# A change to a kernel

A Trainium2 kernel in raw Bass. Each change is traced through the code before it is run; then its result is given, and at the end why.

## The inputs

From the reference program:

~~~python
kernel_name = 'mk_metaformer_d2_conv_nchw96_b774d8'
~~~

The reference program's inputs, by name, type and shape:

~~~text
x: float32 [16, 96, 96, 96]
L0_conv_w_mask: float32 [512, 96]
L0_conv_w_i1: float32 [288, 105]
L0_conv_b_i1: float32 [288]
L0_conv_w_i2: float32 [96, 288]
L0_conv_b_i2: float32 [96]
L0_conv_w_l1: float32 [144, 96]
L0_conv_b_l1: float32 [144]
L0_conv_w_l2: float32 [288, 144]
L0_conv_b_l2: float32 [288]
L0_conv_w_conv: float32 [96, 32]
L0_ffn_W1: float32 [384, 96]
L0_ffn_b1: float32 [384]
L0_ffn_W2: float32 [96, 384]
L0_ffn_b2: float32 [96]
L1_ffn_W1: float32 [384, 96]
L1_ffn_b1: float32 [384]
L1_ffn_W2: float32 [96, 384]
L1_ffn_b2: float32 [96]
~~~

## The kernel

This version passes the check below. Parts that the changes do not touch are left out, as marked.

~~~python
from contextlib import ExitStack
from itertools import chain
import numpy as np
import concourse.bass as bass
from concourse import mybir
from concourse.alu_op_type import AluOpType as ALU
F32, BF16, F16 = mybir.dt.float32, mybir.dt.bfloat16, mybir.dt.float16
F8, U16, U32 = mybir.dt.float8e5, mybir.dt.uint16, mybir.dt.uint32
ACT = mybir.ActivationFunctionType
AX = mybir.AxisListType
P = 128
K = 3
J = K * K
PC = 32
PR = P // PC
SLOTS = 8
C = 96
V = 512
HID = 384
HC = HID // P
D1 = C + J
M1 = 3
LH = 72
G = 3
GW = J // G * P
XA = 5
YA = 5
UNITS = G + HC * G + 2
TO_E5M2 = float(2 ** 31)
SHIFTS = [(dv, dh) for dv in (0, -1, 1) for dh in (0, -1, 1)]
CROSS = [(dv, dh) for dv in (-1, 1) for dh in (0, -1, 1)]
WINDOW_PARTS = len(SHIFTS) + len(CROSS)
WIN_TURN = 4
PARTS = dict(fs=4, f1=3, f2=2, f3=1, back=0, tail=-1, root2=-2, columns=-10, pre=-11, rear=-12, rtail=-13)
RING = 16
XT = 4
ROOT_SEED = float(0x5F3759DF)
LRN_POLY = np.polynomial.Chebyshev.interpolate(
    lambda w: (2.0 + w) ** -0.75, 6, domain=[0, 25e-4 * C]).convert(kind=np.polynomial.Polynomial).coef
def score_bank(j):
    return (j if j < WIN_TURN else j + 1) % 2
class Chain:
    def __init__(self, eng, sem, per):
        self.eng, self.sem, self.per = eng, sem, per
    def begin(self, rounds):
        self.base, self.done = (rounds * self.per if self.per else 0), 0
    def add(self, *made):
        for ins in made:
            ins.then_inc(self.sem, 1)
        self.done += len(made)
        assert self.per is None or self.done <= self.per
    def wait(self):
        if not isinstance(self.base, int) or self.base + self.done > 0:
            self.eng.wait_ge(self.sem, self.base + self.done)
    def link(self, *made):
        self.add(*made)
        self.wait()
def wait_past(eng, sem, value):
    if not isinstance(value, int) or value > 0:
        eng.wait_ge(sem, value)
def hold(eng, passed):
    eng.sem_inc(passed, 1)
def landed(tile, p):
    return tile * 8 + (16 - 8 * p)
def build(nc, x_tok, x_chan, wm_in, wi1_in, wi2_in, wl1_in, wl2_in, wconv_in, bmlp_in, ffn_in, shift_in,
          ident_in, iota_in, row_in, table, out):
    NT = x_tok.shape[0]
    NI = NT // SLOTS
    ctx = ExitStack()
    with ctx:
        def sb(name, shape, dt=F32):
            return ctx.enter_context(nc.sbuf_tensor(name, shape, dt))
        def sem(name):
            return ctx.enter_context(nc.semaphore(name))
# ... lines 75 to 81 left out
        wsum = sb("wsum", [P, 4, V // P])
        wcT = sb("wcT", [P, V])
        wi1 = sb("wi1", [D1, M1 * C])
        wi2 = sb("wi2", [C, M1, C])
# ... lines 86 to 105 left out
        xt = sb("xt", [P, XT, J, C])
        xc = [sb(f"xc_{i}", [P, J, P]) for i in range(2)]
        mx = [sb(f"mx_{i}", [P, J]) for i in range(2)]
        st3 = sb("st3", [P, 3, J, 6])
# ... lines 110 to 168 left out
        banks = ctx.enter_context(nc.psum_tensor("banks", [P, 8, 512], F32))
        ps_score = [banks[:, i, :] for i in range(2)]
        ps_a, ps_b = banks[:, 2, :], banks[:, 3, :]
        ffn0, ffn1 = Ffn("ffn0", 0, 4), Ffn("ffn1", 1, 6)
        w_loaded, consts = sem("weights_loaded"), sem("constants_set")
# ... lines 174 to 193 left out
        z3_made, h1_ready, conv_made = sem("z3_made"), sem("h1_ready"), sem("conv_made")
        x1_ready = sem("x1_ready")
        x2_ready = sem("x2_ready")
        lrn_pool, lrn_chain = sem("lrn_pool_chain"), sem("lrn_vector_chain")
        win9_ready, box_made, box_ready = sem("window_parts_ready"), sem("box_made"), sem("box_ready")
# ... lines 199 to 201 left out
        x4_stored = [sem(f"x4_stored_{i}") for i in range(2)]
        passed = {e: sem(f"waits_passed_by_{e}") for e in ("sync", "tensor", "scalar", "vector", "pool")}
        zeroed, rows_filled = sem("zeroed"), sem("rows_filled")
        block = ctx.enter_context(nc.Block())
        class Step:
            def __init__(self, n, slot, like=None):
                k = n * SLOTS + slot
                known = n * SLOTS + slot if isinstance(k, int) else like
                tile = lambda part: k + PARTS[part] if 0 <= known + PARTS[part] < NT else None
                self.fs, self.f1, self.f2, self.f3 = tile("fs"), tile("f1"), tile("f2"), tile("f3")
                self.back, self.tail = tile("back"), tile("tail")
                self.root2, self.columns = tile("root2"), tile("columns")
# ... lines 214 to 217 left out
                self.stats = k + 4 if any(0 <= known + PARTS[x] < NT for x in ("fs", "f3", "tail")) else None
                self.moments = k + 3 if any(0 <= known + PARTS[x] < NT for x in ("f1", "back", "root2")) else None
                self.windows = n - 1 if known % SLOTS == 1 and self.root2 is not None else None
                self.lrn = n - 1 if known % SLOTS == 2 and 0 <= known - 1 + PARTS["root2"] < NT else None
                self.root2_image = n - (0 if known % SLOTS >= 2 else 1)
                self.root2_slot, self.columns_slot = ((known + PARTS[x]) % SLOTS for x in ("root2", "columns"))
                self.columns_image = n - (1 if known % SLOTS >= 2 else 2)
        def steps(eng, body):
            for slot in range(-PARTS["fs"], 0):
                body(Step(0, slot))
            for n in range(min(2, NI)):
                for slot in range(SLOTS):
                    body(Step(n, slot))
            if NI > 3:
                with eng.Fori(2, NI - 1) as n:
                    for slot in range(SLOTS):
                        body(Step(n, slot, 2 * SLOTS + slot))
            if NI > 2:
                for slot in range(SLOTS):
                    body(Step(NI - 1, slot))
            for k in range(NT, NT - PARTS["rtail"]):
                body(Step(*divmod(k, SLOTS)))
        def at(buf, index):
            if isinstance(index, int):
                return buf[:, index]
            s = buf[:, bass.ds(index, 1)]
            return s.rearrange("p s j c -> p (s j) c") if len(buf.shape) == 4 else s.rearrange("p s j -> p (s j)")
        @block.sync
        def _(sp):
            loads = [(ident[:], ident_in), (iota[:], iota_in), (row_base[:], row_in),
                     (wm[:], wm_in.rearrange("(q p) c -> p q c", p=P)),
                     (wi1[:], wi1_in), (wi2[:], wi2_in), (wl1[:], wl1_in), (wl2[:], wl2_in),
                     (wconv[:], wconv_in), (bmlp[:], bmlp_in), (shift[:], shift_in),
                     (w1raw[:], ffn_in["w1"]), (w2raw[:], ffn_in["w2"]), (b1raw[:], ffn_in["b1"]),
                     (b2raw[:], ffn_in["b2"])]
            for dst, src in loads:
                sp.dma_start(dst, src).then_inc(w_loaded, 16)
            def load_pixels(t, p):
                wait_past(sp, score_ready, (t - 1) * J)
                hold(sp, passed["sync"])
                sp.dma_start(xc[p][0:C], x_chan[t] if isinstance(t, int) else
                             x_chan[bass.ds(t, 1)].rearrange("k c j p -> (k c) j p")).then_inc(xc_loaded[p], 16)
            def load_tokens(t, p):
                wait_past(sp, x1_ready, t - XT + 1)
                hold(sp, passed["sync"])
                wait_past(sp, stats_ready, t - 1)
                hold(sp, passed["sync"])
                sp.dma_start(at(xt, t & XT - 1), x_tok[t] if isinstance(t, int) else
                             x_tok[bass.ds(t, 1)].rearrange("k p j c -> (k p) j c")).then_inc(xt_loaded[p], 16)
            sp.wait_ge(table_ready, 1)
            sp.dma_start(table.rearrange("(q p) c -> p q c", p=P), wtab[:]).then_inc(table_stored, 16)
            def body(k):
                if k.fs is not None:
                    load_tokens(k.fs, k.p)
                    load_pixels(k.fs, k.p)
                if k.rtail is not None:
                    sp.wait_ge(x4_ready, k.rtail + 1)
                    hold(sp, passed["sync"])
                    sp.dma_start(out[k.rtail] if isinstance(k.rtail, int) else
                                 out[bass.ds(k.rtail, 1)].rearrange("k p j c -> (k p) j c"),
                                 x4[k.q][:]).then_inc(x4_stored[k.q], 16)
            steps(sp, body)
            for stored in x4_stored:
                sp.wait_ge(stored, 8 * NT + 16)
        @block.tensor
        def _(pe):
            pe.wait_ge(w_loaded, 16 * 15)
            pe.wait_ge(table_ready, 1)
            for q in range(V // P):
                pe.transpose(banks[0:C, 0, q * P:(q + 1) * P], wtab[:, q, C:2 * C], ident[:, :])
            for q in range(2):
                n = LH + q
                for j in range(J):
                    bank = 1 + q * 2 + j // 5
                    last = pe.matmul(banks[0:n, bank, j % 5 * C:(j % 5 + 1) * C], wl2[:, j, q * LH:q * LH + n],
                                     wconv[:, :], start=True, stop=True)
            last.then_inc(w_pe, 1)
            pe.wait_ge(w_act, 1)
            def fill(ffn, tile, first, units):
                for u in range(first, first + units):
                    pe.wait_ge(ffn.taken, tile * UNITS + u + 1)
                    bank = banks[:, ffn.bank + u % 2, :]
                    if u < G:
                        if u == 0:
                            pe.wait_ge(ffn.x8_ready, tile + 1)
                        hold(pe, passed["tensor"])
                        for i in range(J // G):
                            last = pe.matmul(bank[0:C, i * P:(i + 1) * P], ffn.x8[:, u * G + i, :],
                                             ident_b[:, :], start=True, stop=True)
                    elif u < G + HC * G:
                        c, g = divmod(u - G, G)
                        if c == 0:
                            pe.wait_ge(ffn.taken, tile * UNITS + 2 + g + 1)
                        last = pe.matmul(bank[:, 0:GW], w1q[:, ffn.layer, c * P:(c + 1) * P],
                                         ffn.xT[:, g * GW:(g + 1) * GW], start=True, stop=True)
                    else:
                        j0, j1 = (0, YA) if u == UNITS - 2 else (YA, J)
                        if j0 == 0:
                            pe.wait_ge(ffn.hid_ready, (tile + 1) * HC)
                        for j in range(j0, j1):
                            for c in range(HC):
                                last = pe.matmul(bank[:, (j - j0) * C:(j - j0 + 1) * C],
                                                 ffn.hid[:, c, j * P:(j + 1) * P], w2q[:, ffn.layer, c, :],
                                                 start=(c == 0), stop=(c == HC - 1))
                    last.then_inc(ffn.filled, 1)
            def score(f1, f2, p, j0, j1):
                if j0 == 0:
                    pe.wait_ge(xc_loaded[p], landed(f1, p))
                for j in range(j0, j1):
                    pe.wait_ge(score_taken, f1 * J + j + (2 if j == WIN_TURN else 1))
                    if j == WIN_TURN + 1 and f2 is not None:
                        pe.wait_ge(vidx_ready, f2 + 1)
                    last = pe.matmul(ps_score[score_bank(j)], xc[p][:, j, :], wcT[:, :], start=True, stop=True)
                    last.then_inc(score_ready, 1)
            def win_turn(f2, p):
                pe.wait_ge(win_loaded, (f2 + 1) * 16)
                wait_past(pe, winT_ready, f2)
                pe.transpose(ps_a[0:C, 0:P], win[p][:, :], ident[:, :]).then_inc(win_turned, 1)
            def win_scores(f1, f2):
                pe.wait_ge(winT_ready, f2 + 1)
                pe.wait_ge(score_taken, NT * J + 2 if f1 is None else f1 * J + WIN_TURN + 1)
                pe.matmul(ps_score[0], winT[:, :], wcT[:, :], start=True, stop=True).then_inc(win_scored, 1)
            def mlp_turn(f3):
                pe.wait_ge(inp_ready, f3 + 1)
                wait_past(pe, x1_ready, f3)
                pe.transpose(ps_a[0:D1, 0:P], inp[:, :], ident[:, :]).then_inc(inp_turned, 1)
            def mlp_in(f3):
                pe.wait_ge(inpT_ready, f3 + 1)
                for c in range(M1):
                    last = pe.matmul(ps_b[0:C, c * P:(c + 1) * P], wi1[:, c * C:(c + 1) * C], inpT[:, :],
                                     start=True, stop=True)
                last.then_inc(z1_made, 1)
            def mlp_mid(f3):
                pe.wait_ge(h_ready, f3 + 1)
                for c in range(M1):
                    last = pe.matmul(ps_a[0:C, 0:P], wi2[:, c, :], h[:, c, :], start=(c == 0), stop=(c == M1 - 1))
                last.then_inc(z2_made, 1)
            def mlp_last(f3):
                pe.wait_ge(vcs_ready, f3 + 1)
                for q in range(2):
                    last = pe.matmul(ps_b[0:LH, q * P:(q + 1) * P], wl1[:, q * LH:(q + 1) * LH], vcs[:, :],
                                     start=True, stop=True)
                last.then_inc(z3_made, 1)
            def conv(f3):
                pe.wait_ge(h1_ready, f3 + 1)
                for bank, j0, j1 in ((ps_a, 0, YA), (ps_b, YA, J)):
                    for q in range(2):
                        last = pe.matmul(bank[:, 0:(j1 - j0) * C], h1[:, q, :],
                                         wc[:, q, j0 * C:j1 * C], start=(q == 0), stop=(q == 1))
                last.then_inc(conv_made, 1)
            def window_sums(k, first, end):
                if k.windows is None:
                    return
                if first == 0:
                    pe.wait_ge(win9_ready, k.windows + 1)
                    pe.wait_ge(x1_ready, NT if k.f3 is None else k.f3 + 1)
                box = ps_b[:, 0:SLOTS * J]
                n_col = (SLOTS - 1) * J
                for i in range(first, end):
                    if i < len(SHIFTS):
                        last = pe.matmul(box, shift[:, i, :], win9[:, i, :], start=(i == 0), stop=False)
                    else:
                        dv, dh = CROSS[i - len(SHIFTS)]
                        to, of = (J, 0) if dv < 0 else (0, J)
                        last = pe.matmul(box[:, to:to + n_col], shift[:, i, :],
                                         win9[:, SHIFTS.index((dv, dh)), of:of + n_col], start=False,
                                         stop=(i == WINDOW_PARTS - 1))
                if end == WINDOW_PARTS:
                    last.then_inc(box_made, 1)
            def body(k):
                def scores(j0, j1):
                    if k.f1 is not None:
                        score(k.f1, k.f2, k.q, j0, j1)
                def hidden_units(ffn, tile, first, units):
                    if tile is not None:
                        fill(ffn, tile, G + first, units)
                scores(0, 2)
                if k.tail is not None:
                    fill(ffn0, k.tail, G + HC * G, 2)
                if k.f3 is not None:
                    mlp_turn(k.f3)
                if k.rear is not None:
                    fill(ffn1, k.rear, 0, G)
                if k.lrn is not None:
                    pe.wait_ge(box_ready, k.lrn + 1)
                    hold(pe, passed["tensor"])
                if k.f3 is not None:
                    mlp_in(k.f3)
                if k.f2 is not None:
                    win_turn(k.f2, k.q)
                scores(2, 3)
                hidden_units(ffn1, k.rear, 0, 2)
                scores(3, WIN_TURN)
                if k.f3 is not None:
                    if k.f2 is not None:
                        pe.wait_ge(winT_ready, k.f2 + 1)
                    mlp_mid(k.f3)
                hidden_units(ffn1, k.rear, 2, 2)
                if k.f3 is not None:
                    mlp_last(k.f3)
                if k.f2 is not None:
                    win_scores(k.f1, k.f2)
                hidden_units(ffn1, k.rear, 4, 2)
                scores(WIN_TURN, 5)
                hidden_units(ffn1, k.rear, 6, 3)
                if k.f3 is not None:
                    conv(k.f3)
                scores(5, 6)
                scores(6, 7)
                if k.back is not None:
                    fill(ffn0, k.back, 0, G)
                hidden_units(ffn0, k.back, 0, 2)
                scores(7, 8)
                hidden_units(ffn0, k.back, 2, 2)
                window_sums(k, 0, 5)
                scores(8, J)
                hidden_units(ffn0, k.back, 4, 2)
                window_sums(k, 5, 10)
                hidden_units(ffn0, k.back, 6, 3)
                if k.rear is not None:
                    fill(ffn1, k.rear, G + HC * G, 2)
                window_sums(k, 10, WINDOW_PARTS)
            steps(pe, body)
        @block.scalar
        def _(act):
            def copy(dst, src):
                return nc.scalar.activation(dst, src, ACT.Copy)
            nc.scalar.sem_inc(ffn0.taken, 2)
            nc.scalar.sem_inc(ffn1.taken, 2)
            act.wait_ge(w_pe, 1)
            act.wait_ge(rows_filled, 1)
            copy(wcT[0:C, :], banks[0:C, 0, :])
            for q in range(2):
                copy(wc[0:LH + q, q, 0:5 * C], banks[0:LH + q, 1 + 2 * q, 0:5 * C])
                last = copy(wc[0:LH + q, q, 5 * C:J * C], banks[0:LH + q, 2 + 2 * q, 0:4 * C])
            last.then_inc(w_act, 1)
            def take(ffn, tile, first, units):
                for u in range(first, first + units):
                    act.wait_ge(ffn.filled, tile * UNITS + u + 1)
                    bank = banks[:, ffn.bank + u % 2, :]
                    if u < G:
                        last = copy(ffn.xT[0:C, u * GW:(u + 1) * GW], bank[0:C, 0:GW])
                    elif u < G + HC * G:
                        c, g = divmod(u - G, G)
                        last = copy(ffn.hid[:, c, g * GW:(g + 1) * GW], bank[:, 0:GW])
                    else:
                        j0, j1 = (0, YA) if u == UNITS - 2 else (YA, J)
                        if j0 == 0:
                            act.wait_ge(ffn.f_ready, tile + 1)
                        last = copy(ffn.y[:, j0:j1, :].rearrange("p j c -> p (j c)"), bank[:, 0:(j1 - j0) * C])
                    last.then_inc(ffn.taken, 1)
            def norm(ffn, x, scale_c, bias_c, j0=0, j1=J):
                hold(act, passed["scalar"])
                for j in range(j0, j1):
                    last = nc.scalar.activation(ffn.x8[:, j, :], x[:, j, :], ACT.Identity, bias=bias_c[:, j:j + 1],
                                                scale=scale_c[:, j:j + 1], saturate=False)
                if j1 == J:
                    last.then_inc(ffn.x8_ready, 1)
            def lrn_pixels(k, j0, j1):
                if k.pre is None:
                    return
                if j0 == 0:
                    act.wait_ge(cols_ready, k.pre + 1)
                    wait_past(act, x4_ready, k.pre - XT + 1)
                    hold(act, passed["scalar"])
                for j in range(j0, j1):
                    last = nc.scalar.activation(x3[:, k.pre3, j, :], at(x2, k.pre & RING - 1)[:, j, :],
                                                ACT.Identity, bias=cols[k.q][:, 1, j:j + 1],
                                                scale=cols[k.q][:, 0, j:j + 1])
                if j1 == XA:
                    last.then_inc(x3_ready, 1)
            def norm1(k, j0, j1):
                if k.pre is None:
                    return
                if j0 == 0:
                    act.wait_ge(x3_ready, k.pre + 1)
                if j1 == J:
                    act.wait_ge(x3_rest_ready, k.pre + 1)
                norm(ffn1, x3[:, k.pre3], cols[k.q][:, 2, :], cols[k.q][:, 3, :], j0, j1)
            def body(k):
                def take_hidden(ffn, tile, first, units):
                    if tile is not None:
                        take(ffn, tile, G + first, units)
                if k.tail is not None:
                    take(ffn0, k.tail, G + HC * G, 2)
                lrn_pixels(k, 0, 1)
                if k.f3 is not None:
                    act.wait_ge(inp_turned, k.f3 + 1)
                    copy(inpT[:, :], ps_a[0:D1, 0:P]).then_inc(inpT_ready, 1)
                if k.rear is not None:
                    take(ffn1, k.rear, 0, G)
                lrn_pixels(k, 1, 2)
                if k.f3 is not None:
                    act.wait_ge(z1_made, k.f3 + 1)
                    for c in range(M1):
                        last = nc.scalar.activation(z1[:, c * P:(c + 1) * P], ps_b[0:C, c * P:(c + 1) * P],
                                                    ACT.Identity, bias=bmlp[:, c:c + 1])
                    last.then_inc(z1_ready, 1)
# ... lines 516 to 526 left out
                if k.f3 is not None:
                    act.wait_ge(z3_made, k.f3 + 1)
                    for q in range(2):
                        last = nc.scalar.activation(h1[0:LH, q, :], ps_b[0:LH, q * P:(q + 1) * P], ACT.Relu,
                                                    bias=bmlp[0:LH, M1 + 1 + q:M1 + 2 + q])
                    last.then_inc(h1_ready, 1)
# ... lines 533 to 535 left out
                if k.back is not None:
                    act.wait_ge(root_ready, k.moments + 1)
                    act.wait_ge(x1_ready, k.back + 1)
                    norm(ffn0, x1[k.p], roots[k.p][:, 0, :], nb1)
                norm1(k, 0, 3)
# ... lines 541 to 551 left out
        def _(dve):
# ... lines 553 to 560 left out
            nc.vector.memset(wc[:], 0.0)
            for operand in (*xc, wcT, winT, w1q, ffn0.xT, ffn1.xT):
                last = nc.vector.memset(operand[C:P], 0.0)
            last.then_inc(rows_filled, 1)
# ... lines 565 to 621 left out
            MOMENTS = 7
            mc = Chain(dve, mom_chain, MOMENTS)
            def moments(tile, p):
                dve.wait_ge(stats_ready, tile + 1)
                wait_past(dve, root_ready, tile)
                wait_past(dve, kept, tile - 6)
                hold(dve, passed["vector"])
                mc.begin(tile)
                of = lambda i: st3[:, :, :, i]
# ... lines 631 to 649 left out
            def group_stats(which, src, between):
                hold(dve, passed["vector"])
                for j in range(J):
                    last = nc.vector.bn_stats(st3[:, which, j, :], src[:, j, :])
                    run(between, 1)
                return last
            def score_max(f1, p, j0, j1):
                for j in range(j0, j1):
                    dve.wait_ge(score_ready, f1 * J + j + 1)
                    nc.vector.tensor_reduce(mx[p][:, j:j + 1], ps_score[score_bank(j)], AX.X,
                                            ALU.max).then_inc(score_taken, 1)
            f1c = Chain(dve, f1_chain, 5)
            def select(f1, p):
                dve.wait_ge(score_taken, (f1 + 1) * J + 2)
                dve.wait_ge(root_ready, f1 + 1)
                f1c.begin(f1)
                f1c.add(nc.vector.tensor_tensor(sim[p][:, :], mx[p][:, :], roots[p][:, 3, :], ALU.mult))
                yield
                f1c.wait()
                hold(dve, passed["vector"])
                f1c.add(nc.vector.max(top[p][:, :], sim[p][:, :]))
                yield
                f1c.wait()
                hold(dve, passed["vector"])
                f1c.add(nc.vector.max_index(jidx[:, :], top[p][:, :], sim[p][:, :]))
                yield
                f1c.wait()
                wait_past(dve, win_loaded, f1 * 16)
                hold(dve, passed["vector"])
                nc.vector.tensor_tensor(xrow[:, :], jidx[:, 0:1], row_base[:, f1:f1 + 1] if isinstance(f1, int) else
                                        row_base[:, bass.ds(f1, 1)], ALU.add).then_inc(xrow_ready, 1)
                f1c.add(nc.vector.tensor_copy(jf[:, :], jidx[:, 0:1]))
                yield
# ... lines 683 to 693 left out
            def win_vector(f2, between):
                dve.wait_ge(win_scored, f2 + 1)
                hold(dve, passed["vector"])
                f2c.begin(f2)
                f2c.add(nc.vector.max(vtop[:, :], ps_score[0]))
                next(between, None)
                f2c.wait()
                hold(dve, passed["vector"])
                nc.vector.max_index(vidx[:, :], vtop[:, :], ps_score[0]).then_inc(vidx_ready, 1)
                next(between, None)
            def mlp_input(f3, q, between):
                top_q = top[q][:, 0:1]
                dve.wait_ge(prod_dot_ready, f3 + 1)
                dve.wait_ge(pick_ready, f3 + 1)
                dve.wait_ge(win_loaded, (f3 + 1) * 16)
                f3c.begin(f3)
                f3c.link(nc.vector.tensor_reduce(dots[:, :], half_dot[:, :, :], AX.X, ALU.add),
                         nc.vector.tensor_scalar(mix[:, 0:1], wrstd[q][:, 0:1], top_q, None, ALU.mult),
                         nc.vector.tensor_scalar(mix[:, 1:2], top_q, -1.0, 1.0, ALU.mult, ALU.add))
                f3c.add(nc.vector.tensor_tensor(inp[:, C:D1], dots[:, :], roots[q][:, 3, :], ALU.mult),
                        nc.vector.tensor_scalar(wnorm[:, :], win[q][:, :], wmean[q][:, 0:1], mix[:, 0:1],
                                                ALU.subtract, ALU.mult))
                f3c.wait()
                run(between, 1)
                nc.vector.scalar_tensor_tensor(out=inp[:, 0:C], in0=wrow[:, 0:C], scalar=mix[:, 1:2],
                                               in1=wnorm[:, :], op0=ALU.mult, op1=ALU.add).then_inc(inp_ready, 1)
            def leaky(f2):
                dve.wait_ge(z1_ready, f2 + 1)
                nc.vector.scalar_tensor_tensor(out=h[:].rearrange("c m p -> c (m p)"), in0=z1[:, :], scalar=0.2,
                                               in1=z1[:, :], op0=ALU.mult, op1=ALU.max).then_inc(h_ready, 1)
            def residual1(f2, q):
                dve.wait_ge(conv_made, f2 + 1)
                wait_past(dve, x2_ready, f2 - 1)
                x_in = at(xt, f2 & XT - 1)
                for bank, j0, j1 in ((ps_a, 0, YA), (ps_b, YA, J)):
                    last = nc.vector.tensor_tensor(x1[q][:, j0:j1, :].rearrange("p j c -> p (j c)"),
                                                   x_in[:, j0:j1, :].rearrange("p j c -> p (j c)"),
                                                   bank[:, 0:(j1 - j0) * C], ALU.add)
                last.then_inc(x1_ready, 1)
            def hidden(ffn, tile, between):
                def relu(c):
                    dve.wait_ge(ffn.taken, tile * UNITS + 2 + G + (c + 1) * G)
                    nc.vector.tensor_scalar(ffn.hid[:, c, :], ffn.hid[:, c, :], b1q[:, ffn.layer, c:c + 1], 0.0,
                                            ALU.add, ALU.max).then_inc(ffn.rounded, 1)
                def round_up(c):
                    dve.wait_ge(ffn.rounded, tile * HC + c + 1)
                    bits = ffn.hid[:, c, :].bitcast(U16)
                    nc.vector.tensor_scalar(bits, bits, TO_E5M2, TO_E5M2, ALU.add,
                                            ALU.subtract).then_inc(ffn.hid_ready, 1)
                relu(0)
                run(between, 1)
                for c in range(1, HC):
                    relu(c)
                    run(between, 1)
                    round_up(c - 1)
                    run(between, 1)
                round_up(HC - 1)
            def ffn_bias(ffn, tile, added):
                dve.wait_ge(ffn.taken, (tile + 1) * UNITS + 2)
                wait_past(dve, added, tile)
                b2 = b2q[:, ffn.layer, :].rearrange("p (o c) -> p o c", o=1).broadcast_to([P, J, C])
                nc.vector.tensor_tensor(ffn.f[:, :, :], ffn.y[:, :, :], b2, ALU.add).then_inc(ffn.f_ready, 1)
            def lrn_columns(n, pre):
                alpha, beta, rstd, bias = (cols_i[:, i, :, :].rearrange("p s j -> p (s j)") for i in range(4))
                w, t, rg, arg, xh = (lbuf[:, i, :] for i in range(5))
                dve.wait_ge(box_made, n + 1)
                if pre is not None:
                    wait_past(dve, cols_ready, pre + 1)
                lc.begin(n)
                nc.vector.tensor_scalar(w, ps_b[:, 0:SLOTS * J], 1e-4, None,
                                        ALU.mult).then_inc(box_ready, 1)
                yield
                dve.wait_ge(box_ready, n + 1)
                lc.add(nc.vector.tensor_scalar(t, w, float(LRN_POLY[-1]), None, ALU.mult))
                yield
                for c in LRN_POLY[-2:0:-1]:
                    lc.wait()
                    lc.add(nc.vector.scalar_tensor_tensor(out=t, in0=t, scalar=float(c), in1=w, op0=ALU.add,
                                                          op1=ALU.mult))
                    yield
                lc.wait()
                lc.add(nc.vector.scalar_tensor_tensor(out=rg, in0=t, scalar=float(LRN_POLY[0]), in1=rstd_i,
                                                      op0=ALU.add, op1=ALU.mult))
                yield
                lc.wait()
                lc.add(nc.vector.tensor_scalar(alpha, rg, 1.0, None, ALU.add),
                       nc.vector.scalar_tensor_tensor(out=beta, in0=twice_i, scalar=-0.5, in1=rg,
                                                      op0=ALU.mult, op1=ALU.mult))
                yield
                lc.wait()
                lc.add(nc.vector.tensor_tensor(t, alpha, alpha, ALU.mult))
                yield
                lc.wait()
                lc.add(nc.vector.tensor_tensor(arg, t, ssq_i, ALU.mult))
                yield
                lc.wait()
                lc.add(nc.vector.tensor_scalar(arg, arg, 1.0 / C, 1e-5, ALU.mult, ALU.add))
                yield
                lc.wait()
                yield from inverse_root(lc, arg, rstd, t, xh)
                lc.wait()
                assert lc.done == lc.per
                nc.vector.scalar_tensor_tensor(out=bias, in0=twice_i, scalar=-0.5, in1=rstd, op0=ALU.mult,
                                               op1=ALU.mult).then_inc(lrn_ready, 1)
                yield
            def run(between, count=None):
                while count != 0 and next(between, "end") != "end":
                    count = None if count is None else count - 1
            def body(k):
                between = pixel_roots(k) if k.moments is not None else iter(())
                def scores(j0, j1, links=0):
                    for j in range(j0, j1):
                        if k.f1 is not None:
                            score_max(k.f1, k.p, j, j + 1)
                        run(between, links)
                factors = lrn_columns(k.lrn, k.pre) if k.lrn is not None else iter(())
                run(factors, 1)
                if k.f3 is not None:
                    mlp_input(k.f3, k.p, between)
                run(between)
                if k.rtail is not None:
                    ffn_bias(ffn1, k.rtail, x4_ready)
                if k.tail is not None:
                    ffn_bias(ffn0, k.tail, x2_ready)
                scores(0, 2)
                if k.f3 is not None:
                    leaky(k.f3)
                scores(2, WIN_TURN)
                if k.fs is not None:
                    dve.wait_ge(xt_loaded[k.p], landed(k.fs, k.p))
                    last = group_stats(1, at(xt, k.fs & XT - 1), between)
                if k.f2 is not None:
                    win_vector(k.f2, between)
                between = factors
                scores(WIN_TURN, 5, 2)
                if k.tail is not None:
                    dve.wait_ge(x2_ready, k.tail + 1)
                    last = group_stats(2, at(x2, k.tail & RING - 1), between)
                if k.rear is not None:
                    hidden(ffn1, k.rear, between)
                scores(5, 7, 1)
                if k.f3 is not None:
                    residual1(k.f3, k.q)
                scores(7, 8)
                if k.f3 is not None:
                    dve.wait_ge(x1_ready, k.f3 + 1)
                    last = group_stats(0, x1[k.q], between)
                run(between)
                if k.stats is not None:
                    last.then_inc(stats_ready, 1)
                scores(8, J)
                between = chain(select(k.f1, k.p) if k.f1 is not None else (),
                                moments(k.stats, k.q) if k.stats is not None else ())
                if k.back is not None:
                    hidden(ffn0, k.back, between)
                run(between)
            steps(dve, body)
        @block.gpsimd
        def _(pool):
            tt = nc.gpsimd.tensor_tensor
            for stored in x4_stored:
                nc.gpsimd.sem_inc(stored, 16)
            pool.wait_ge(consts, 1)
            tt(wsum[:, 1, :], wsum[:, 0, :], pow_half[:, 0:V // P], ALU.pow).then_inc(w_root_ready, 1)
            def gather_pixel(f1, p):
                pool.wait_ge(xrow_ready, f1 + 1)
                wait_past(pool, inp_ready, f1 - 1)
                hold(pool, passed["pool"])
                nc.gpsimd.indirect_dma_start(
                    out=win[p][:, :], out_offset=None, in_=x_tok.rearrange("t p j c -> (t p j) c"),
                    in_offset=bass.IndirectOffsetOnAxis(ap=xrow[:, 0:1], axis=0)).then_inc(win_loaded, 16)
            def gather(f2):
                pool.wait_ge(vidx_ready, f2 + 1)
                wait_past(pool, inp_ready, f2)
                hold(pool, passed["pool"])
                nc.gpsimd.indirect_dma_start(
                    out=wrow[:, :], out_offset=None, in_=table[:, :],
                    in_offset=bass.IndirectOffsetOnAxis(ap=vidx[:, 0:1], axis=0)).then_inc(wrow_loaded, 16)
            def dot_product(f2):
                pool.wait_ge(wrow_loaded, (f2 + 1) * 16)
                hold(pool, passed["pool"])
                unit = wrow[:, C:2 * C].rearrange("p (o c) -> p o c", o=1).broadcast_to([P, J, C])
                tt(prod_dot[:, :, :], at(xt, f2 & XT - 1), unit, ALU.mult).then_inc(dot_chain, 1)
                pool.wait_ge(dot_chain, f2 + 1)
                tt(half_dot[:, :, :], prod_dot[:, :, 0:C // 2], prod_dot[:, :, C // 2:C],
                   ALU.add).then_inc(prod_dot_ready, 1)
            def ffn_output(ffn, tile, x, dst, ready):
                pool.wait_ge(ffn.f_ready, tile + 2)
                hold(pool, passed["pool"])
                tt(dst, x, ffn.f[:, :, :], ALU.add).then_inc(ready, 1)
            def tile_columns(k):
                pool.wait_ge(lrn_ready, k.columns_image + 1)
                wait_past(pool, ffn1.x8_ready, k.columns - 1)
                hold(pool, passed["pool"])
                nc.gpsimd.tensor_copy(cols[k.p][:, :, :], cols_i[:, :, k.columns_slot, :]).then_inc(cols_ready, 1)
            def lrn_rest(k):
                pool.wait_ge(cols_ready, k.pre + 1)
                wait_past(pool, x4_ready, k.pre - XT + 1)
                hold(pool, passed["pool"])
                n = J - XA
                alpha, beta = (cols[k.q][:, i, XA:J].rearrange("p (j o) -> p j o", o=1).broadcast_to([P, n, C])
                               for i in range(2))
                x3_rest = x3[:, k.pre3, XA:J, :]
                tt(x3_rest, at(x2, k.pre & RING - 1)[:, XA:J, :], alpha, ALU.mult).then_inc(x3_chain, 1)
                pool.wait_ge(x3_chain, k.pre + 1)
                tt(x3_rest, x3_rest, beta, ALU.add).then_inc(x3_rest_ready, 1)
            def keep_root2(k):
                pool.wait_ge(root_ready, k.moments + 1)
                wait_past(pool, lrn_ready, k.root2_image)
                hold(pool, passed["pool"])
                nc.gpsimd.tensor_copy(img[:, :, k.root2_slot, :], pix[k.p][:, :, 2, :]).then_inc(kept, 1)
            lp = Chain(pool, lrn_pool, 13)
            def window_parts(n):
                lp.begin(n)
                pool.wait_ge(kept, (n + 1) * SLOTS)
                hold(pool, passed["pool"])
                lp.link(tt(r2_i[:, :], rstd_i, rstd_i, ALU.mult))
                lp.link(tt(sq_i[:, :], ssq_i, r2_i[:, :], ALU.mult))
                s3 = sq_i[:, :].rearrange("p (m j) -> p m j", j=K)
                own, left, right = (row[:, i, :].rearrange("p (m j) -> p m j", j=K) for i in range(3))
                col = lambda a, j: a[:, :, j:j + 1]
                lp.link(tt(col(right, 2), col(s3, 0), col(s3, 1), ALU.add),
                        tt(col(left, 0), col(s3, 1), col(s3, 2), ALU.add),
                        nc.gpsimd.tensor_copy(col(left, 1), col(s3, 2)),
                        nc.gpsimd.tensor_copy(col(right, 1), col(s3, 0)))
                lp.link(*[tt(col(own, j), col(right, 2), col(s3, 2), ALU.add) for j in range(K)])
                r3 = row[:, :, :].rearrange("p h (m i j) -> p h m i j", i=K, j=K)
                w3 = win9[:, :, :].rearrange("p (v h) (m i j) -> p v h m i j", v=3, i=K, j=K)
                line = lambda i: r3[:, :, :, i, :]
                part = lambda v, i: w3[:, v, :, :, i, :]
                lp.link(tt(part(2, 2), line(0), line(1), ALU.add),
                        tt(part(1, 0), line(1), line(2), ALU.add),
                        nc.gpsimd.tensor_copy(part(1, 1), line(2)),
                        nc.gpsimd.tensor_copy(part(2, 1), line(0)))
                tt(part(0, 0), part(2, 2), line(2), ALU.add)
                tt(part(0, 1), part(2, 2), line(2), ALU.add)
                tt(part(0, 2), part(2, 2), line(2), ALU.add).then_inc(win9_ready, 1)
            def body(k):
                if k.moments is not None:
                    pool.wait_ge(root_ready, k.moments + 1)
# ... lines 934 to 945 left out
                if k.f2 is not None:
                    dot_product(k.f2)
                if k.root2 is not None and k.windows is None:
                    keep_root2(k)
                if k.columns is not None:
                    tile_columns(k)
                if k.f1 is not None:
                    gather_pixel(k.f1, k.p)
            nc.gpsimd.memset(row[:], 0.0)
            nc.gpsimd.memset(win9[:], 0.0).then_inc(zeroed, 1)
# ... lines 956 to 959 left out
_WEIGHTS = ("w_mask", "w_i1", "b_i1", "w_i2", "b_i2", "w_l1", "b_l1", "w_l2", "b_l2", "w_conv")
def shift_matrices():
    m = np.zeros((P, len(SHIFTS) + len(CROSS), P), np.float32)
    for r in range(PR):
        for c in range(PC):
            for i, (dv, dh) in enumerate(SHIFTS):
                if 0 <= r + dv < PR and 0 <= c + dh < PC:
                    m[(r + dv) * PC + c + dh, i, r * PC + c] = 1
            for i, (dv, dh) in enumerate(CROSS):
                if not 0 <= r + dv < PR and 0 <= c + dh < PC:
                    m[(r + dv) % PR * PC + c + dh, len(SHIFTS) + i, r * PC + c] = 1
    return m
# ... lines 972 to 982 left out
    both = lambda f: np.stack([f(a[f"L{i}_ffn_W1"], a[f"L{i}_ffn_b1"], a[f"L{i}_ffn_W2"], a[f"L{i}_ffn_b2"])
                               for i in range(2)], 1)
# ... lines 985 to 1004 left out
def kernel(**inputs):
# ... lines 1006 to 1009 left out
    ap = {k: nc.dram_tensor(k + "_in", v.shape, F32, kind="ExternalInput").ap() for k, v in arrays.items()}
    tiles = arrays["x_tok"].shape[0]
    table = nc.dram_tensor("vector_table", (V, 2 * C), F32, kind="Internal").ap()
    out = nc.dram_tensor("out_tok", (tiles, P, J, C), F32, kind="ExternalOutput").ap()
# ... lines 1014 to 1020 left out
~~~

## The check

Each version is built for the chip and then run in the instruction-level simulator with its race detector on. The run must end, and the outputs must be finite and agree with the reference within bounds. A version can fail by a data race, a semaphore race, a deadlock, NaN or inf, wrong values, a read of memory that it has not written, or a refusal by the build. The simulator fills memory that was never written with NaN and refuses most reads of bytes that still belong to an earlier tile. The race detector takes semaphore waits and drains, with what follows from them, as order. Queue order serves between TensorE's matmuls and transposes, except in the row-tile case below; on another engine it does not order a compute instruction's write after an earlier compute instruction's read, whatever the distance. It also counts as data races, when nothing orders them, two engines on one PSUM bank and 32-partition quadrant, reads included; two matmuls from different row tiles of one tiling mode into one bank and quadrant; and two Pool instructions in which different Q7 cores both read or both write the same 16 partitions, the cores being counted from each operand's start partition. A wait on an engine's compute instruction covers its earlier compute instructions. Most reads of SBUF or PSUM bytes last written under another tensor's name are refused, padding included.

## Change 1, to the kernel above

~~~diff
--- before.py
+++ after.py
@@ -337,6 +337,11 @@
                 pe.wait_ge(winT_ready, f2 + 1)
                 pe.wait_ge(score_taken, NT * J + 2 if f1 is None else f1 * J + WIN_TURN + 1)
                 pe.matmul(ps_score[0], winT[:, :], wcT[:, :], start=True, stop=True).then_inc(win_scored, 1)
+            def keep_busy(f1, f3, p):
+                wait_past(pe, x1_ready, f3)
+                hold(pe, passed["tensor"])
+                for j in range(2):
+                    pe.matmul(ps_b, xc[p][:, j, :], wcT[:, :], start=True, stop=True)
             def mlp_turn(f3):
                 pe.wait_ge(inp_ready, f3 + 1)
                 wait_past(pe, x1_ready, f3)
@@ -395,6 +400,8 @@
                 if k.tail is not None:
                     fill(ffn0, k.tail, G + HC * G, 2)
                 if k.f3 is not None:
+                    if k.f1 is not None and k.lrn is None:
+                        keep_busy(k.f1, k.f3, k.q)
                     mlp_turn(k.f3)
                 if k.rear is not None:
                     fill(ffn1, k.rear, 0, G)
@@ -810,12 +817,12 @@
                 run(factors, 1)
                 if k.f3 is not None:
                     mlp_input(k.f3, k.p, between)
+                scores(0, 2)
                 run(between)
                 if k.rtail is not None:
                     ffn_bias(ffn1, k.rtail, x4_ready)
                 if k.tail is not None:
                     ffn_bias(ffn0, k.tail, x2_ready)
-                scores(0, 2)
                 if k.f3 is not None:
                     leaky(k.f3)
                 scores(2, WIN_TURN)
~~~

### Trace

1. The diff, hunk by hunk.
   - Hunk 1 defines `keep_busy(f1, f3, p)` on PE: a wait on `x1_ready`, a `hold`, and two matmuls from `xc[p]` and `wcT` into all 512 columns of `ps_b` (bank 3).
   - Hunk 2 calls it before `mlp_turn` when f3 and f1 exist and `k.lrn` is None, with p = `k.q`.
   - Hunk 3 moves the DVE's `scores(0, 2)` ahead of `run(between)` and both `ffn_bias` calls. It touches `score_ready`, `score_taken`, `mx[k.p]` and banks 0 and 1.

2. Operands. `xc` is [P, J, P], so `xc[p][:, j, :]` is a 128x128 stationary operand. `wcT` is [P, 512], and the fp32 output is 2 KiB, one bank exactly. `score` uses the same pair. Rows 0..95 of `xc` come from the load, and rows 96..127 from `memset(operand[C:P], 0.0)`. PE's `pe.wait_ge(w_act, 1)` follows ACT's `rows_filled` wait, so both the memset and the `wcT` copy are ordered before the reads.

3. Is the `xc` buffer loaded, and could it be reloaded under the new reads? `scores(0, 2)` runs first in PE's body and executes `pe.wait_ge(xc_loaded[p], landed(f1, p))` with the same k.q. The next load into that buffer is tile f1+2, which waits for `score_ready` at (f1+1)*9. The increments of scores 2..8 of tile f1 come after `keep_busy` on PE, and a wait on them covers the earlier matmuls. The reload is ordered.

4. Who still reads bank 3 when `keep_busy` writes it?
   - f3 = 0 gives no wait. Bank 3 was last used by the setup for `wc`, which ACT copied before `w_act`, and PE waited on that.
   - f3 = 5 waits for `x1_ready` >= 5, so `residual1` of tiles 0..4 is done. The earlier ACT reads of z1 and z3 precede it through `z1_ready`, `h_ready` and `h1_ready`, since PE's conv waits for `h1_ready`.
   - The last f3, NT-1, comes at k = NT-2. There f1 = NT+1 is None, so no call is made.

5. The box sums are the other tenant of bank 3. At k = 9 `windows` is 0 and `window_sums` accumulates at the end of the body, after that step's `keep_busy`, with `start=(i == 0)` on the first part. At k = 10 `lrn` is 0 and `keep_busy` is skipped. DVE reads `ps_b[:, 0:SLOTS * J]` and increments `box_ready`, and PE waits for it before `mlp_in`. At k = 11 the call returns, after that wait. At k = 2 `lrn` is None because root2 of the step before would be -1, and no box exists. In the Fori the `like` value gives slot 2 a non-None lrn each trip, so the same guard holds.

6. Do the new bits or data leak into a later result? `mlp_in`, `mlp_last`, conv's q = 0 and part 0 of the box all start with `start=True` in bank 3. By the Trainium skill's PSUM page such a matmul clears the bits of the bank in its quadrants. The extra columns stay unread until rewritten. PE-to-PE writes are kept by queue order, with no row tiles. `z1_made` follows the dummy matmuls, so ACT's read of z1 is ordered behind them.

7. Can PE stall on the new wait? `mlp_turn` already waits for `x1_ready` at f3 right afterwards. The value comes from the previous step's `residual1`, so no new dependence arises. `hold` increments a semaphore that no printed line waits on.

8. DVE move: could it close a cycle? At step k DVE now needs scores 0 and 1 of tile k+3 before it finishes `pixel_roots` and the biases. PE's own waits for them are `score_taken` at f1*9+1 and f1*9+2. With the surplus of 2 seen in `NT * J + 2` they need only the previous step's reductions. The xc load waits for tile k+1's scores and for x1 and stats of earlier steps.
   PE must also finish step k-1: `hid_ready`, ACT's takes and `win9_ready`. Pool's `root_ready` wait there is `moments`+1 of step k-1, which DVE has passed. `ffn_output` needs that step's biases, also passed. Pool lines 934 to 945 are left out; the printed waits name no step-k DVE result.

9. DVE hazards of the move. `score_max` overwrites `mx[k.p]`, last read by `select` two steps earlier. That read is `f1c.add(...)` followed by `f1c.wait()`, so the overwrite is ordered. Banks 0 and 1 are read behind `score_ready`.
   `scores(0, 2)` has links = 0, and `run(between, 0)` advances nothing, so `pixel_roots` (left out) stays suspended and is finished by `run(between)`. Its chain waits move with it. `select` still waits for `root_ready` at the end of the body.

10. Weighing. No fault was found. The riskiest new access is the full-bank write to `ps_b` around the box sums and `residual1`. It is closed by `wait_past(pe, x1_ready, f3)` and the `k.lrn is None` guard, with `box_ready` waited on in the skipped step. The remaining doubt lies in the left-out Pool and `pixel_roots` lines. The forecast is a pass.

Verdict before the run: it passes the check (chance of passing: 91 in 100).

### Result

The version passed the check. It also gave the right result on a Trainium2 chip.

## Why change 1 passed

A near version failed with a data race:

~~~text
PsumBankConflict: PSUM bank conflict (core 0): PE WRITE(banks) and the earlier DVE READ(banks) both use PSUM bank 3, partitions 0-31, and nothing orders them: the earlier instruction is DVE instruction #1014 and engine PE is only synchronized with DVE instructions through #1004.
Prior Instruction I-13297 : DVE TensorScalarPtr wait:S[box_made]>=1 out=[dt.float32@lbuf_set:[[360, 128], [1, 72]]] in=[dt.float32@banks_set+1536:[[4096, 128], [1, 72]], 0.0001] op0=AluOpType.mult reverse0=False op1=AluOpType.bypass reverse1=False apply_transpose=False is_tensor_scalar_addr=False is_scalar_tensor_tensor=False is_tensor_tensor_scan=False negate_second_output=False  update:S[box_ready]++1
[cut]
~~~

From that version to this one:

~~~diff
--- before.py
+++ after.py
@@ -401,5 +401,5 @@
                     fill(ffn0, k.tail, G + HC * G, 2)
                 if k.f3 is not None:
-                    if k.f1 is not None:
+                    if k.f1 is not None and k.lrn is None:
                         keep_busy(k.f1, k.f3, k.q)
                     mlp_turn(k.f3)
~~~

The easiest place to break is PSUM bank 3, which holds `ps_b` and, at an image's end, the box sums. PE finishes them in the step where `k.windows` is set. DVE reads them one step later, in `lrn_columns`, and then increments `box_ready`. PE waits for `box_ready` only at `if k.lrn is not None:`, which comes after the place where `keep_busy` is called. The wait inside `keep_busy`, `wait_past(pe, x1_ready, f3)`, covers the previous step's `residual1` and nothing of the later box read.

The near version called `keep_busy` in that step too. Its message names the pair in part: a PE write of bank 3 against the DVE instruction that waits on `box_made` and updates `box_ready`, with PE synchronized only through DVE #1004 while the read is #1014. The PE instruction is not printed; it is likely the first `keep_busy` matmul of the step with `k.lrn` 0. The added `and k.lrn is None` drops the call there, so the next PE write of the bank is `mlp_in`, behind the wait.

The deciding rule is the checker's, shown by the message: two engines on one bank and quadrant need an order. The PSUM page of the Trainium skill states the same hazard for the chip. Elsewhere `x1_ready` orders DVE's reads of the bank before the write, and `start=True` on the next groups discards the dummy sums.

The trace in hindsight. Step 5 decided it: it traced the box sums from k = 9 to the DVE read at k = 10 and found `keep_busy` skipped there, ahead of the `box_ready` wait. That is the pair in the near version's message. Recounted: a reload of `xc` waits for (f1+1)*9 scores; `k.lrn` is None at k = 2 and 0 at k = 10; the waits at f1*9+1 and f1*9+2, less the surplus of 2, need f1*9-1 and f1*9 reductions. Steps 8 and 9 rested partly on the left-out `pixel_roots` and Pool lines. The pass settles that doubt for the simulator: the earlier `scores(0, 2)` neither deadlocks nor races. The chip run gave the right result as well.

To carry over. When filler matmuls are added into a PSUM bank that other work shares, list every reader of that bank on other engines, those that run only in some steps included, and check that a wait covering each read stands before the new write and not just later in the same step.
